# A change to a kernel

A Trainium2 kernel in raw Bass. Each change is traced through the code before it is run; then its result is given, and at the end why.

## The inputs

From the reference program:

~~~python
kernel_name = 'mk_vit_tower_cls_d1_tok_img256_r4_bac19c'
~~~

The reference program's inputs, by name, type and shape:

~~~text
x: float32 [8, 64, 128, 64]
cls_tok: float32 [1, 1, 64]
L0_tok_W: float32 [64, 1152]
L0_attn_WQ: float32 [64, 64]
L0_attn_WK: float32 [64, 64]
L0_attn_WV: float32 [64, 64]
L0_ffn_Wr: float32 [64, 8]
L0_ffn_br: float32 [8]
L0_ffn_W1: float32 [8, 64, 64]
L0_ffn_b1: float32 [8, 64]
L0_ffn_g1: float32 [8, 64]
L0_ffn_be1: float32 [8, 64]
L0_ffn_m1: float32 [8, 64]
L0_ffn_v1: float32 [8, 64]
L0_ffn_W2: float32 [8, 64, 64]
L0_ffn_b2: float32 [8, 64]
L0_ffn_g2: float32 [8, 64]
L0_ffn_be2: float32 [8, 64]
L0_ffn_m2: float32 [8, 64]
L0_ffn_v2: float32 [8, 64]
L0_ffn_Wo: float32 [8, 64, 64]
L0_ffn_bo: float32 [8, 64]
~~~

## The kernel

This version passes the check below. Parts that the changes do not touch are left out, as marked.

~~~python
from contextlib import ExitStack
import numpy as np
import concourse.bass as bass
from concourse import mybir
F32 = mybir.dt.float32
F32R = mybir.dt.float32r
ALU = mybir.AluOpType
ACT = mybir.ActivationFunctionType
AX = mybir.AxisListType.X
NB, C, T, V = 8, 64, 128, 64
D = 64
NTOK = 16
PATCH = 16
STEP = 8
S = V * NTOK
NT = S // 128
# ... lines 17 to 20 left out
CH = 512
QG = 4
# ... lines 23 to 26 left out
def dft_table():
# ... lines 28 to 36 left out
    for half in range(2):
        for r in range(4):
            out[64 * half:64 * half + 64, r] = flat[4 * half + r]
# ... lines 40 to 43 left out
def tower(nc, x, cls_tok, tok_W, WQ, WK, WV, Wr, br, W1, b1, g1, be1, m1, v1,
          W2, b2, g2, be2, m2, v2, Wo, bo, ident_in, dft_in, out):
    ctx = ExitStack()
    def sb(name, shape, dt=F32):
        return ctx.enter_context(nc.sbuf_tensor(name, shape, dt))
    def pb(name, shape, dt=F32):
        return ctx.enter_context(nc.psum_tensor(name, shape, dt))
    def sem(name):
# ... lines 52 to 70 stand in the diff
        half_m = UT
        pv = sb("pv", [128, QG, D])
        ot = sb("ot", [128, QG, D])
        E2T = sb("E2T", [128, NB, CH])
        h1 = sb("h1", [128, 2, NPAIR, CH])
        t2b = sb("t2b", [128, NPAIR, CH])
        ident = sb("ident", [128, 128])
        dft = sb("dft", [128, 5, NRI])
        Wef = sb("Wef", [128, 5, 2, D])
        A32 = sb("A32", [128, 2, D])
# ... lines 81 to 111 left out
        st = sb("st", [128, 4, NT])
# ... lines 113 to 143 left out
        O32 = [xc[:, QG * i:QG * i + QG, :] for i in range(2)]
        t2 = [(EPs[:, CH * e:CH * e + CH] if e < 4 else t2b[:, e - 4, :]) for e in range(NEXP)]
        yT = [UT, Z[:, 0:CH]]
        Sp = [pb(f"Sp{i}", [128, 2 * CH]) for i in range(2)]
        PTp = [pb(f"PTp{i}", [128, CH]) for i in range(2)]
        M0 = pb("M0", [128, CH])
        M1 = pb("M1", [128, CH])
        L1p = [[Sp[i][:, CH * c:CH * c + CH] for c in range(2)] for i in range(2)]
        L2p = [PTp[0], PTp[1]]
        ld_first, ld_w, ld_x, ld_ffn, ld_bn, st_cls = (
            sem(n) for n in "ld_first ld_w ld_x ld_ffn ld_bn st_cls".split())
        wt_copied, evn_mul, evn_sum, odd_mul, odd_sum = (
            sem(n) for n in "wt_copied evn_mul evn_sum odd_mul odd_sum".split())
        y_ready, z_done, zt_ready, h_done = (
            sem(n) for n in "y_ready z_done zt_ready h_done".split())
        n1_sum, n1_mean, n1_cent, n1_sq, n1_ss, n1_var, n1_rstd = (
            sem(n) for n in "n1_sum n1_mean n1_cent n1_sq n1_ss n1_var n1_rstd".split())
        e_done, sr_ready, sr_done, r0_done = (
            sem(n) for n in "e_done sr_ready sr_done r0_done".split())
        et_ready, et_done, g_ready, g0_done, g1_done = (
            sem(n) for n in "et_ready et_done g_ready g0_done g1_done".split())
        s_ready, max_done, negm_done, exp_done, tri_done, p_done, pt_ready, pt_done = (
            sem(n) for n in "s_ready max_done negm_done exp_done tri_done p_done pt_ready pt_done".split())
        u_ready, u_done, o_ready, p0_arg, p0_exp, p0_done, tot_done, rinv_done = (
            sem(n) for n in "u_ready u_done o_ready p0_arg p0_exp p0_done tot_done rinv_done".split())
        a0_done, ot_done, pv_done, pvs_done, h2_done = (
            sem(n) for n in "a0_done ot_done pv_done pvs_done h2_done".split())
        n2_sum, n2_mean, n2_cent, n2_sq, n2_ss, n2_var, n2_rstd = (
            sem(n) for n in "n2_sum n2_mean n2_cent n2_sq n2_ss n2_var n2_rstd".split())
        e2_done, feat_done, e2t_ready, e2t_done = (
            sem(n) for n in "e2_done feat_done e2t_ready e2t_done".split())
        passed_pool, passed_dve = (
            sem(n) for n in "passed_pool passed_dve".split())
        l1_ready, h1_done, l2_ready, t_done = (
            sem(n) for n in "l1_ready h1_done l2_ready t_done".split())
        l3_ready, y_done, tr_ready, oa_done, o_done, hw_done = (
            sem(n) for n in "l3_ready y_done tr_ready oa_done o_done hw_done".split())
        st_half = [sem(f"st_half{c}") for c in range(2)]
# ... lines 182 to 195 left out
        pool_steps, act_steps, dve_steps, pe_steps = (sem(engine) for engine in once)
        def nth(step, n):
            engine, = (steps for steps in once.values() if step in steps)
            return [0, *(place + 1 for place, name in enumerate(engine) if name == step)][max(n, 0)]
        def up_to_last(batches):
            return min(batches, NB) if isinstance(batches, int) else batches
        def at(value):
            return max(value, 0) if isinstance(value, int) else value
# ... lines 204 to 209 left out
        def chunks(t):
            if t < QG:
                return [(t, 0, t + 1)]
            return [(QG + 2 * (t - QG), 0, QG), (QG + 2 * (t - QG) + 1, QG, t - QG + 1)]
        NCH = 12
        def place(t):
            return 2 * (t % QG) + t // QG
        block = ctx.enter_context(nc.Block())
        @block.sync
        def _(sp):
            sp.dma_start(Wraw, tok_W.rearrange("d (g c) -> d g c", c=C)).then_inc(ld_first, 16)
            sp.dma_start(dft[:, :, :], dft_in.rearrange("p (r g) -> p r g", r=5)).then_inc(ld_first, 16)
            sp.dma_start(ident[:, :], ident_in).then_inc(ld_first, 16)
            for n, src in enumerate((WQ, WK, WV)):
                sp.dma_start(qkv[:, n, :], src).then_inc(ld_w, 16)
# ... lines 225 to 237 stand in the diff
            for half in range(2):
                sp.dma_start(W2f[64 * half:64 * half + 64, :, :],
                               W2.rearrange("(a s) h k -> s h a k", s=2)[half, :, :, :]).then_inc(ld_ffn, 16)
            for half in range(2):
                sp.dma_start(Wof[64 * half:64 * half + 64, :, :], Wo.rearrange("e h k -> h e k")).then_inc(ld_ffn, 16)
# ... lines 243 to 250 stand in the diff
                sp.dma_start(dst, O32[c][:, :, :]).then_inc(st_half[c], 16)
            sp.wait_ge(o_done, 1)
            sp.dma_start(out[:, 0, :], Oc[:, :]).then_inc(st_cls, 16)
            with sp.Fori(0, NB) as b:
                store(2 * b, b, 0)
                store(2 * b + 1, b, 1)
            sp.wait_ge(st_half[0], at(16 * NB))
            sp.wait_ge(st_half[1], at(16 * NB))
            sp.wait_ge(st_cls, 16)
        @block.gpsimd
        def _(pool):
# ... lines 262 to 268 left out
            pool.wait_ge(ld_first, 48)
# ... lines 270 to 274 left out
            pool.tensor_scalar(st[:, 2, 0:1], st[:, 1, 0:1], 1.0 / D, EPS_LN, ALU.mult, ALU.add).then_inc(pool_steps, 1)
            pool.wait_ge(pool_steps, nth("c_var", 1))
            pool.wait_ge(pool_steps, nth("const_set", 1))
            pool.tensor_tensor(st[:, 3, 0:1], st[:, 2, 0:1], half_m[:, 0:1], ALU.pow).then_inc(pool_steps, 1)
# ... lines 279 to 295 left out
            def ln1_rstd(b):
                pool.wait_ge(n1_ss, at(b + 1))
                pool.sem_inc(passed_pool)
                pool.tensor_scalar(st[:, 2, :], st[:, 1, :], 1.0 / D, EPS_LN, ALU.mult, ALU.add).then_inc(n1_var, 1)
                pool.wait_ge(n1_var, at(b + 1))
                pool.sem_inc(passed_pool)
                pool.tensor_tensor(st[:, 3, :], st[:, 2, :], cst[:, 8:8 + NT], ALU.pow).then_inc(n1_rstd, 1)
# ... lines 303 to 308 left out
            def add_rest(b, g):
                pool.wait_ge(a0_done, at(2 * b + g + 1))
                pool.sem_inc(passed_pool)
                pool.tensor_tensor(pv[:, :, :], bc(pz[:, 4, :], D), bct(v0B[:, :], QG), ALU.mult).then_inc(pv_done, 1)
# ... lines 313 to 316 left out
                pool.wait_ge(ot_done, at(2 * b + g + 1))
# ... lines 318 to 334 left out
            pool.wait_ge(ld_ffn, 16 * 9)
# ... lines 336 to 341 left out
            def body(b, q, first=False, last=False):
                for t in range(NT):
                    if t < NT - 1:
                        tri(b, t + 1)
                    elif not last:
                        tri(b + 1, 0)
                    if not first:
                        if t == 2:
# ... lines 350 to 359 stand in the diff
            body(0, 0, first=True)
            with pool.Fori(0, NB // 2 - 1) as j:
                body(2 * j + 1, 1)
                body(2 * j + 2, 0)
            body(NB - 1, 1, last=True)
# ... lines 365 to 375 left out
            def resid(b, c):
                hb = Hb(b, QG * c, QG)
                pool.tensor_tensor(hb, hb, wob[:, QG * c:QG * c + QG, :], ALU.add).then_inc(hw_done, 1)
# ... lines 379 to 384 left out
        def _(act):
            def copy(dst, src):
                return act.activation(dst, src, ACT.Copy)
            for n in range(3):
                act.wait_ge(pe_steps, nth("wraw_T", n + 1))
                if n < 2:
                    src = Sp[n][:, 0:CH] if n == 0 else Sp[1][:, 0:CH]
                if n == 0:
                    copy(WTe[:, :, 0:5], Sp[0][:, 0:5 * D].rearrange("p (g d) -> p d g", d=D)).then_inc(wt_copied, 1)
                elif n == 1:
                    copy(WTe[:, :, 5:10], Sp[0][:, CH:CH + 5 * D].rearrange("p (g d) -> p d g", d=D)).then_inc(wt_copied, 1)
                else:
                    copy(WTo, Sp[1][:, 0:8 * D].rearrange("p (g d) -> p d g", d=D)).then_inc(wt_copied, 1)
            act.wait_ge(pe_steps, nth("a_ready", 1))
            for i in range(2):
                copy(A32[:, i, :], M1[:, 0:D]).then_inc(act_steps, 1)
            copy(AT32[:, :], M1[0:64, D:2 * D]).then_inc(act_steps, 1)
            copy(WVT[:, :], M1[:, 2 * D:3 * D]).then_inc(act_steps, 1)
            copy(bn[:, :, :, :], M1[:, 320:360].rearrange("p (n l a) -> p n l a", n=5, l=2)).then_inc(act_steps, 1)
            act.wait_ge(dve_steps, nth("c_cent", 1))
            act.activation(e0B[:, :], c1B[:, :], ACT.Square).then_inc(act_steps, 1)
            act.wait_ge(pe_steps, nth("c_e0T", 1))
            copy(e0T[:, :], M1[0:64, 3 * D:3 * D + 128]).then_inc(act_steps, 1)
            act.wait_ge(pe_steps, nth("c_vec", 1))
            copy(ag[:, :, :], M1[:, 0:2 * D].rearrange("p (a d) -> p a d", a=2)).then_inc(act_steps, 1)
            copy(v0B[:, :], M1[:, 2 * D:3 * D]).then_inc(act_steps, 1)
            act.wait_ge(pool_steps, nth("ag_z", 1))
            for c in range(2):
                copy(agT[64 * c:64 * c + 64, 2 * c:2 * c + 2], M1[64 * c:64 * c + 64, 384:386]).then_inc(act_steps, 1)
            def z_copy(b):
                act.wait_ge(y_ready, at(b + 1))
                act.wait_ge(zt_ready, at(b))
                copy(Zv, M0[:, :].rearrange("p (n v) -> p v n", n=NTOK)).then_inc(z_done, 1)
            def h_copy(b):
                act.wait_ge(zt_ready, at(b + 1))
                copy(Hb(b).rearrange("p (c i) d -> p c i d", c=2), M0[:, :].rearrange("p (i c d) -> p c i d", c=2, d=D))\
# ... lines 421 to 434 stand in the diff
                n = 128 * (t + 1)
                act.activation(EP[:, t % 2, 0:n], Sp[t % 2][:, 0:n], ACT.Exp, bias=negm[q][:, t:t + 1],
                               scale=SCALE).then_inc(exp_done, 1)
            def pt_copy(b, t):
                for i, k0, n in chunks(t):
                    act.wait_ge(pt_ready, at(NCH * b + i + 1))
                    g, tq = t // QG, t % QG
                    if tq == 0:
                        act.wait_ge(u_ready, at(2 * (b - 1) + g + 1))
                    copy(PT[g][:, k0:k0 + n, 128 * tq:128 * tq + 128],
                         PTp[i % 2][:, 0:128 * n].rearrange("p (k q) -> p k q", q=128)).then_inc(pt_done, 1)
            def u_copy(b, g):
                act.wait_ge(u_ready, at(2 * b + g + 1))
                act.wait_ge(o_ready, at(2 * b + g))
                copy(UT[:, :], M1[:, :]).then_inc(u_done, 1)
# ... lines 450 to 452 left out
            def ln2_sq(b):
# ... lines 454 to 456 left out
                act.activation(e232[:, :, :], xc2[:, :, :], ACT.Square).then_inc(n2_sq, 1)
            def e2t_copy(b):
                act.wait_ge(e2t_ready, at(b + 1))
                copy(E2T[:, bass.ds(b, 1), :], M1[:, :].unsqueeze(1)).then_inc(e2t_done, 1)
            z_copy(0)
            h_copy(0)
            ln1_sq(0, 0)
            act.wait_ge(pe_steps, nth("bn_rows", 1))
            copy(s2B, PTp[0][:, 0:NPAIR * D]).then_inc(act_steps, 1)
            act.wait_ge(pool_steps, nth("bn_c2z", 1))
            for s, c2 in enumerate((PTp[0][:, 256:260], PTp[1][:, 256:260])):
                act.activation(negc2[:, s:NEXP:2], c2, ACT.Copy, scale=-1.0).then_inc(act_steps, 1)
# ... lines 469 to 488 stand in the diff
                            u_copy(b - 1, 1)
                        if t == 4:
                            ln2_sq(b - 1)
                        if t == 7:
                            e2t_copy(b - 1)
# ... lines 494 to 512 stand in the diff
            class_exp(b, 1)
            act.wait_ge(dve_steps, nth("k_neg", 1))
            act.activation(clsS[:, 3:4], clsS[:, 2:3], ACT.Exp).then_inc(act_steps, 1)
            ln2_sq(b)
            e2t_copy(b)
            act.wait_ge(dve_steps, nth("k_cent", 1))
            act.activation(e2c[:, :], ccx[:, :], ACT.Square).then_inc(act_steps, 1)
            act.wait_ge(pe_steps, nth("k_eT", 1))
            copy(e2cT[:, :], M1[0:64, 0:8]).then_inc(act_steps, 1)
            for c in range(2):
                act.wait_ge(pe_steps, nth("q_fT", c + 1))
                act.activation(FT[:, CH * c:CH * c + CH], Sp[0][0:64, CH * c:CH * c + CH], ACT.Copy, scale=1.0 / NB)\
                    .then_inc(act_steps, 1)
            act.wait_ge(pe_steps, nth("q_cm", 1))
            copy(f64[:, :], Sp[1][0:64, CH:CH + 128]).then_inc(act_steps, 1)
            act.wait_ge(dve_steps, nth("q_sub", 1))
            act.activation(gl9[:, :, :], gl9[:, :, :], ACT.Exp).then_inc(act_steps, 1)
            for c in range(3):
                act.wait_ge(pe_steps, nth("q_wT", c + 1))
                n = QG if c < 2 else 1
                copy(wT[:, CH * c:CH * c + 128 * n], PTp[c % 2][0:8, 0:128 * n]).then_inc(act_steps, 1)
            for i in range(NPAIR):
                act.wait_ge(pe_steps, nth("q_bc", i + 1))
                copy(WB[:, 2 * i:2 * i + 2, :], Sp[i % 2][:, :].rearrange("p (e s) -> p e s", e=2)).then_inc(act_steps, 1)
# ... lines 537 to 542 left out
            def y_copy(b, c):
                act.wait_ge(l3_ready, at(4 * b + 4))
                act.wait_ge(tr_ready, at(2 * b + c - 1))
                copy(yT[c][:, :], (M0, M1)[c][:, :]).then_inc(y_done, 1)
# ... lines 547 to 553 left out
            copy(yTc[:, :], M1[0:64, 32:40]).then_inc(act_steps, 1)
# ... lines 555 to 569 left out
        def _(dve):
            dve.wait_ge(ld_first, 48)
            dve.wait_ge(ld_w, 64)
            dve.reduce_sum(st[:, 0, 0:1], c0B[:, :], AX).then_inc(dve_steps, 1)
            dve.wait_ge(dve_steps, nth("c_sum", 1))
            dve.tensor_scalar(st[:, 0, 0:1], st[:, 0, 0:1], -1.0 / D, None, ALU.mult).then_inc(dve_steps, 1)
            dve.wait_ge(dve_steps, nth("c_mean", 1))
            dve.tensor_scalar(c1B[:, :], c0B[:, :], st[:, 0, 0:1], None, ALU.add).then_inc(dve_steps, 1)
            dve.wait_ge(wt_copied, 2)
            for r in range(5):
# ... lines 580 to 582 left out
                dve.reduce_sum(sumE[:, r, :], prE, AX).then_inc(evn_sum, 1)
                dve.wait_ge(odd_mul, at(r + 1))
                dve.reduce_sum(sumO[:, r, :], prO, AX).then_inc(odd_sum, 1)
            dve.wait_ge(evn_sum, 5)
            dve.wait_ge(odd_sum, 5)
            dve.tensor_tensor(Wef[:, :, 0, :], sumE, sumO, ALU.add).then_inc(dve_steps, 1)
            dve.tensor_tensor(Wef[:, :, 1, :], sumE, sumO, ALU.subtract).then_inc(dve_steps, 1)
            dve.wait_ge(act_steps, nth("c_sq", 1))
            dve.reduce_sum(st[:, 1, 0:1], e0B[:, :], AX).then_inc(dve_steps, 1)
            dve.wait_ge(pool_steps, nth("c_rstd", 1))
            dve.tensor_scalar(e0B[:, :], c1B[:, :], st[:, 3, 0:1], None, ALU.mult).then_inc(dve_steps, 1)
            dve.wait_ge(act_steps, nth("c_vecc", 2))
# ... lines 595 to 597 left out
            dve.reduce_sum(w00[:, :], c1B[:, :], AX).then_inc(dve_steps, 1)
            def ln1_centre(b):
                dve.wait_ge(h_done, at(b + 1))
                dve.sem_inc(passed_dve)
                dve.reduce_sum(st[:, 0, :], Hb(b), AX).then_inc(n1_sum, 1)
                dve.wait_ge(n1_sum, at(b + 1))
                dve.tensor_scalar(st[:, 0, :], st[:, 0, :], -1.0 / D, None, ALU.mult).then_inc(n1_mean, 1)
                dve.wait_ge(n1_mean, at(b + 1))
# ... lines 606 to 614 stand in the diff
                                  ALU.mult).then_inc(e_done, 1)
            def ln1_sr(b, q):
                dve.wait_ge(sr_ready, at(b + 1))
# ... lines 618 to 626 stand in the diff
                dve.wait_ge(max_done, at(8 * b + t + 1))
                dve.tensor_scalar(negm[q][:, t:t + 1], rmax[:, t:t + 1], sr[q][:, place(t), 0:1], -SCALE,
                                  ALU.max, ALU.mult).then_inc(negm_done, 1)
            def mask(b, q, t):
                dve.wait_ge(tri_done, at(8 * b + t + 1))
                dve.wait_ge(pt_ready, at(NCH * b + (chunks(t)[0][0])))
                n = 128 * (t + 1)
                dve.scalar_tensor_tensor(out=EP[:, 2, 0:n], in0=Sp[t % 2][:, 0:n], scalar=0.0, in1=EP[:, t % 2, 0:n],
                                         op0=ALU.not_equal, op1=ALU.mult,
                                         accum_out=rsum[q][:, t:t + 1]).then_inc(p_done, 1)
            def class_arg(b, q, g):
                ts = slice(QG * g, QG * g + QG)
# ... lines 639 to 641 left out
            def p0_rest(b, q, g):
                ts = slice(QG * g, QG * g + QG)
# ... lines 644 to 654 left out
            def o_norm(b, g):
                dve.wait_ge(o_ready, at(2 * b + g + 1))
                dve.wait_ge(h2_done, at(2 * b + g))
                dve.tensor_tensor(ot[:, :, :], M1[:, 0:QG * D].rearrange("p (t d) -> p t d", d=D), bc(pz[:, 3, :], D),
                                  ALU.mult).then_inc(ot_done, 1)
            def ln2_centre(b):
                dve.wait_ge(h2_done, at(2 * b + 2))
                dve.sem_inc(passed_dve)
                dve.reduce_sum(st2[:, 0, :], Hb(b), AX).then_inc(n2_sum, 1)
# ... lines 664 to 667 left out
            def ln2_ss(b):
                dve.wait_ge(n2_sq, at(b + 1))
                dve.reduce_sum(st2[:, 1, :], e232[:, :, :], AX).then_inc(n2_ss, 1)
            def ln2_e(b):
                dve.wait_ge(n2_rstd, at(b + 1))
                dve.tensor_tensor(e2tok, xc2[:, :, :].rearrange("p (c i) d -> p c i d", c=2),
                                  st2[:, 3, :].rearrange("p (c i) -> p c i", c=2).unsqueeze(3).to_broadcast([128, 2, QG, D]),
                                  ALU.mult).then_inc(e2_done, 1)
            ln1_centre(0)
# ... lines 677 to 683 stand in the diff
            def body(b, q, first=False, last=False):
                for t in range(NT):
                    if t < NT - 1:
                        smax(b, q, t + 1)
# ... lines 688 to 693 stand in the diff
                        if t == 1:
# ... lines 695 to 722 stand in the diff
                body(2 * j + 2, 0)
            body(NB - 1, 1, last=True)
            b = NB - 1
            class_arg(b, 1, 1)
# ... lines 727 to 729 left out
            dve.reduce_max(clsS[:, 0:1], PTp[0][0:8, 0:128], AX).then_inc(dve_steps, 1)
# ... lines 731 to 748 left out
            dve.reduce_sum(clsS[:, 7:8], h2c[:, :], AX).then_inc(dve_steps, 1)
# ... lines 750 to 754 left out
            dve.reduce_sum(clsS[:, 9:10], e2c[:, :], AX).then_inc(dve_steps, 1)
# ... lines 756 to 761 left out
            dve.reduce_max(gs9[:, 0, :], gl9[:, :, :], AX).then_inc(dve_steps, 1)
# ... lines 763 to 765 left out
            dve.reduce_sum(gs9[:, 1, :], gl9[:, :, :], AX).then_inc(dve_steps, 1)
# ... lines 767 to 783 left out
            dve.tensor_copy(wob[:, NT, :], PTp[1][:, 128:128 + D]).then_inc(dve_steps, 1)
# ... lines 785 to 791 left out
            def out_add(b, c):
# ... lines 793 to 796 left out
                dve.tensor_tensor(O32[c][:, :, :], y[:, :, 0, :], Hb(b, QG * c, QG), ALU.add).then_inc(oa_done, 1)
# ... lines 798 to 808 left out
            dve.tensor_tensor(Oc[:, :], M0[0:8, 0:D], h2c[:, :], ALU.add).then_inc(o_done, 1)
# ... lines 810 to 820 left out
        def _(pe):
            ON = dict(start=True, stop=True)
            pe.wait_ge(ld_first, 48)
            order = [NF * i + g for i in range(2) for g in range(0, NF, 2)] + [NF * i + g for i in range(2) for g in range(1, NF, 2)]
            for n, gidx in enumerate(order):
                bank, c0 = (Sp[0], D * n) if n < 5 else (Sp[0], CH + D * (n - 5)) if n < 10 else (Sp[1], D * (n - 10))
                for row in (0, 64):
                    ins = pe.matmul(bank[row:row + 64, c0:c0 + D], Wraw[:, gidx, :], ident[0:64, 0:64], **ON)
                if n in (4, 9, 17):
                    ins.then_inc(pe_steps, 1)
            pe.wait_ge(ld_w, 64)
            pe.wait_ge(ld_bn, 160)
            pe.transpose(M1[:, 320:360], bnr[:, :], ident[0:40, 0:40]).then_inc(pe_steps, 1)
            pe.matmul(M1[0:64, D:2 * D], qkv[:, 1, :], qkv[:, 0, :], **ON)
            for row in (0, 64):
# ... lines 836 to 857 stand in the diff
                pe.wait_ge(z_done, at(b + 1))
                for i in range(QG):
                    ins = pe.transpose(M0[:, 128 * i:128 * i + 128], Z[:, 128 * i:128 * i + 128], ident[:, :])
# ... lines 861 to 876 stand in the diff
                for i in range(QG):
                    ins = pe.matmul(Sp[0][:, 4 * i:4 * i + 4], eT[q][:, 128 * i:128 * i + 128], agT[:, :], **ON)
                ins.then_inc(sr_ready, 1)
            def score(b, q, t):
                if t == 0:
                    pe.wait_ge(sr_done, at(b + 1))
                if t < QG:
                    pe.wait_ge(g0_done, at(b + 1))
                else:
                    pe.wait_ge(g1_done, at(b + 1))
# ... lines 887 to 898 stand in the diff
                    ins.then_inc(pt_ready, 1)
# ... lines 900 to 907 stand in the diff
                    half = slice(D * (k % 2), D * (k % 2) + D)
                    ins = pe.matmul(M1[half, q0:CH], e32[q][:, place(k), :], PT[g][:, k, q0:CH],
                                    start=(k < 2), stop=(k >= nk - 2), skip_group_check=True)
                ins.then_inc(u_ready, 1)
            def o_group(b, g):
                pe.wait_ge(u_done, at(2 * b + g + 1))
                for i in range(QG):
                    rows = slice(0, D if g == 0 and i == 0 else 128)
                    ins = pe.matmul(M1[:, D * i:D * i + D], UT[rows, 128 * i:128 * i + 128], WVT[rows, :], **ON)
                ins.then_inc(o_ready, 1)
            def e2_turn(b):
                pe.wait_ge(e2_done, at(b + 1))
                for i in range(QG):
# ... lines 921 to 928 stand in the diff
            pe.wait_ge(act_steps, nth("c_e0Tc", 1))
            pe.matmul(M1[:, 0:D], e0T[:, :], AT32[:, :], **ON)
            pe.matmul(M1[:, D:2 * D], e0T[:, :], A32[0:64, 0, :], **ON)
            for c in range(2):
# ... lines 933 to 940 stand in the diff
                pe.matmul(PTp[0][64 * s:64 * s + 64, 0:NPAIR * D], onesf[:, 0:64],
                          dgs.rearrange("p (a n) -> p a n", a=NPAIR)[:, :, 64 * s:64 * s + 64], **ON)
            for c in range(2):
                for s in range(2):
# ... lines 945 to 957 stand in the diff
                ins = pe.matmul(PTp[1][0:NEXP, 0:D], c2sel[:, NEXP * e:NEXP * e + NEXP], Wof[0:64, e, :],
                                start=(e == 0), stop=(e == NEXP - 1))
            ins.then_inc(pe_steps, 1)
            def body(b, q, first=False, last=False, y_next=True):
# ... lines 962 to 1012 stand in the diff
            u_group(b, 1, 1)
            pe.transpose(PTp[0][0:8, 0:128], r0max[:, :], ident[:, :]).then_inc(pe_steps, 1)
            o_group(b, 1)
            pe.wait_ge(ot_done, at(2 * NB))
            e2_turn(b)
            pe.wait_ge(feat_done, at(NB + 1))
            for c in range(2):
                for i in range(QG):
                    t = QG * c + i
                    ins = pe.transpose(Sp[0][0:64, 128 * t:128 * t + 128], feat[:, t, :], ident[:, :])
                ins.then_inc(pe_steps, 1)
            pe.wait_ge(dve_steps, nth("k_e2", 1))
            pe.wait_ge(e2t_done, at(NB))
            pe.transpose(M1[0:64, 0:8], e2c[:, :], ident[0:8, 0:8]).then_inc(pe_steps, 1)
            pe.matmul(Sp[1][0:64, CH:CH + 128], e2c[:, :], cst[0:8, 0:1].to_broadcast([8, 128]), **ON).then_inc(pe_steps, 1)
# ... lines 1028 to 1031 left out
            pe.matmul(Sp[1][:, NEXP * NT:NEXP * NT + NEXP], f64[:, :], Wr_s[:, :], **ON).then_inc(pe_steps, 1)
# ... lines 1033 to 1055 left out
            def layer1(b, p):
                for c in range(2):
                    rows = slice(64 * c, 64 * c + 64)
                    pe.wait_ge(h1_done, at(8 * b + 2 * p + c - 3))
                    pe.matmul(L1p[p % 2][c], W1f[rows, 128 * p:128 * p + 128],
                              E2T[rows, b, :], **ON).then_inc(l1_ready, 1)
            def layer2(b, p):
                pe.wait_ge(t_done, at(8 * b + 2 * p))
                pe.wait_ge(h1_done, at(8 * b + 2 * p + 2))
                for c in range(2):
                    for s in range(2):
                        rows = slice(64 * s, 64 * s + 64)
# ... lines 1068 to 1070 left out
            def layer3(b, j):
# ... lines 1072 to 1074 left out
                for s in range(2):
                    for c in range(2):
                        rows = slice(64 * c, 64 * c + 64)
# ... lines 1078 to 1090 left out
            for p in range(NPAIR):
                pe.wait_ge(act_steps, nth("c_h1", p + 1))
                for s in range(2):
                    rows = slice(64 * s, 64 * s + 64)
# ... lines 1095 to 1098 left out
            for e in range(NEXP):
                ins = pe.matmul(M1[0:64, 32:40], Wof[0:64, e, :], t2c[:, e, :], start=(e == 0), stop=(e == NEXP - 1),
                                skip_group_check=True)
# ... lines 1102 to 1104 left out
            pe.transpose(M0[0:8, 0:64], yTc[:, :], ident[0:64, 0:64]).then_inc(pe_steps, 1)
# ... lines 1106 to 1155 left out
~~~

## The check

Each version is built for the chip and then run in the instruction-level simulator with its race detector on. The run must end, and the outputs must be finite and agree with the reference within bounds. A version can fail by a data race, a semaphore race, a deadlock, NaN or inf, wrong values, a read of memory that it has not written, or a refusal by the build. The simulator fills memory that was never written with NaN and refuses most reads of bytes that still belong to an earlier tile.

## Change 1, to the kernel above

~~~diff
--- before.py
+++ after.py
@@ -52,19 +52,21 @@
         return ctx.enter_context(nc.semaphore(name))
     with ctx:
         XW = sb("XW", [128, NPAIR * (S + 128)])
-        X = XW[:, 0:4096].rearrange("p (j r v) -> p j r v", j=16, r=4)
+        X1 = sb("X1", [128, 4096])
+        X = [x_[:, 0:4096].rearrange("p (j r v) -> p j r v", j=16, r=4) for x_ in (XW, X1)]
         WB = XW[:, 0:4096].rearrange("p (e s) -> p e s", e=NEXP)
         Z = sb("Z", [128, S])
         Zv = Z[:, 0:CH].rearrange("p (v n) -> p v n", n=NTOK)
         H = sb("H", [128, NB, NT * D])
         xc = sb("xc", [128, NT, D])
+        sq = sb("sq", [128, NT, D])
         e32 = [sb(f"e32_{i}", [128, NT, D]) for i in range(2)]
         prod = sb("prod", [128, NT, 2, D])
         xc2 = sb("xc2", [128, NT, D])
         e232 = sb("e232", [128, NT, D])
         feat = sb("feat", [128, NT, D])
         eT = [sb(f"eT{i}", [128, CH]) for i in range(2)]
-        G = sb("G", [128, S])
+        G = [sb(f"G{i}", [128, S]) for i in range(2)]
         EP = sb("EP", [128, 3, S])
         PT = [sb(f"PT{g}", [128, 4 * (g + 1), CH]) for g in range(2)]
         UT = sb("UT", [128, CH])
@@ -225,13 +227,14 @@
             sp.dma_start(c0B[:, :], cls_tok[0, :, :].to_broadcast([128, D])).then_inc(ld_w, 16)
             for n, src in enumerate((g1, g2, v1, v2, b1, b2, m1, m2, be1, be2)):
                 sp.dma_start(bnr[NPAIR * n:NPAIR * n + NPAIR, :], src.rearrange("(a s) k -> a (s k)", s=2)).then_inc(ld_bn, 16)
-            def load_x(b):
-                sp.wait_ge(y_ready, at(b))
+            def load_x(b, q):
+                sp.wait_ge(y_ready, at(b - 1))
                 for half in range(2):
                     src = x[bass.ds(b, 1), :, :, :].rearrange("a c (j h r) v -> (a c) j h (r v)", h=2, r=4)
-                    sp.dma_start(X[64 * half:64 * half + 64, :, :, :].rearrange("p j r v -> p j (r v)"),
+                    sp.dma_start(X[q][64 * half:64 * half + 64, :, :, :].rearrange("p j r v -> p j (r v)"),
                                  src[:, :, half, :]).then_inc(ld_x, 16)
-            load_x(0)
+            load_x(0, 0)
+            load_x(1, 1)
             for half in range(2):
                 sp.dma_start(W1f[64 * half:64 * half + 64, :].rearrange("p (e h) -> p e h", e=NEXP),
                                W1.rearrange("e d h -> d e h")).then_inc(ld_ffn, 16)
@@ -243,8 +246,9 @@
             sp.dma_start(Wr_s[:, :], Wr).then_inc(ld_ffn, 16)
             sp.dma_start(bo_s[:, :], bo).then_inc(ld_ffn, 16)
             sp.dma_start(brB[:, :], br.rearrange("(a e) -> a e", a=1).to_broadcast([128, NEXP])).then_inc(ld_ffn, 16)
-            with sp.Fori(1, NB) as b:
-                load_x(b)
+            with sp.Fori(1, NB // 2) as j:
+                load_x(2 * j, 0)
+                load_x(2 * j + 1, 1)
             def store(k, b, c):
                 sp.wait_ge(o_done, at(k + 2))
                 dst = out[bass.ds(b, 1), 1 + CH * c:1 + CH * (c + 1), :].rearrange("a (t p) d -> p (a t) d", p=128)
@@ -350,10 +354,10 @@
                             add_rest(b - 1, 1)
                         if t == 5:
                             ln2_rstd(b - 1)
-                        if t == 6:
+                        if t == 7:
                             ln2_feat(b - 1)
                     if not last:
-                        if t == 4:
+                        if t == 1:
                             ln1_rstd(b + 1)
                     if t == 6:
                         add_rest(b, 0)
@@ -421,14 +425,14 @@
                     .then_inc(h_done, 1)
             def ln1_sq(b, q):
                 act.wait_ge(n1_cent, at(b + 1))
-                act.wait_ge(u_ready, at(2 * (b - 1)))
-                act.activation(e32[q][:, :, :], xc[:, :, :], ACT.Square).then_inc(n1_sq, 1)
+                act.activation(sq[:, :, :], xc[:, :, :], ACT.Square).then_inc(n1_sq, 1)
             def et_copy(b, q):
                 act.wait_ge(et_ready, at(b + 1))
-                copy(eT[q][:, :], M0[:, :]).then_inc(et_done, 1)
-            def g_left(b):
+                copy(eT[q][:, :], M1[:, :]).then_inc(et_done, 1)
+            def g_copy(b, q):
                 act.wait_ge(g_ready, at(b + 1))
-                copy(G[:, 0:CH], M0[:, :]).then_inc(g0_done, 1)
+                copy(G[q][:, CH:S], PTp[0][:, :]).then_inc(g1_done, 1)
+                copy(G[q][:, 0:CH], M1[:, :]).then_inc(g0_done, 1)
             def expo(b, q, t):
                 act.wait_ge(negm_done, at(8 * b + t + 1))
                 act.wait_ge(p_done, at(8 * b + t - 1))
@@ -469,20 +473,30 @@
             for s, c2 in enumerate((PTp[0][0:64, 256:260], PTp[1][0:64, 256:260])):
                 copy(c2sel[:, (NEXP + 1) * s::2 * (NEXP + 1)], c2).then_inc(act_steps, 1)
             et_copy(0, 0)
-            g_left(0)
+            g_copy(0, 0)
+            z_copy(1)
             expo(0, 0, 0)
-            def body(b, q, first=False, last=False):
+            h_copy(1)
+            def body(b, q, first=False, last=False, y_next=True):
                 for t in range(NT):
                     if t > 0:
                         pt_copy(b, t - 1)
                     elif not first:
                         pt_copy(b - 1, NT - 1)
-                    if t == 6 and not last:
+                    if t == 3 and not last:
                         et_copy(b + 1, 1 - q)
+                    if t == 4 and not last:
+                        g_copy(b + 1, 1 - q)
+                    if t == 7 and y_next:
+                        z_copy(b + 2)
                     if t < NT - 1:
                         expo(b, q, t + 1)
                     elif not last:
                         expo(b + 1, 1 - q, 0)
+                    if t == 7 and y_next:
+                        h_copy(b + 2)
+                    if t == 0 and not last:
+                        ln1_sq(b + 1, 1 - q)
                     if not first:
                         if t == 1:
                             class_exp(b - 1, 1)
@@ -494,19 +508,13 @@
                     if t == 5:
                         class_exp(b, 0)
                         u_copy(b, 0)
-                    if not last:
-                        if t == 2:
-                            z_copy(b + 1)
-                            h_copy(b + 1)
-                        if t == 3:
-                            ln1_sq(b + 1, 1 - q)
-                        if t == 6:
-                            g_left(b + 1)
             body(0, 0, first=True)
-            with act.Fori(0, NB // 2 - 1) as j:
+            with act.Fori(0, NB // 2 - 2) as j:
                 body(2 * j + 1, 1)
                 body(2 * j + 2, 0)
-            body(NB - 1, 1, last=True)
+            body(NB - 3, 1)
+            body(NB - 2, 0, y_next=False)
+            body(NB - 1, 1, last=True, y_next=False)
             b = NB - 1
             pt_copy(b, NT - 1)
             u_copy(b, 1)
@@ -606,9 +614,10 @@
                 dve.tensor_tensor(xc[:, :, :], Hb(b), bc(st[:, 0, :], D), ALU.add).then_inc(n1_cent, 1)
             def ln1_ss(b, q):
                 dve.wait_ge(n1_sq, at(b + 1))
-                dve.reduce_sum(st[:, 1, :], e32[q][:, :, :], AX).then_inc(n1_ss, 1)
+                dve.reduce_sum(st[:, 1, :], sq[:, :, :], AX).then_inc(n1_ss, 1)
             def ln1_e(b, q):
                 dve.wait_ge(n1_rstd, at(b + 1))
+                dve.wait_ge(u_ready, at(2 * (b - 1)))
                 dve.tensor_tensor(e32[q][:, :, :].rearrange("p (i c) d -> p c i d", c=2),
                                   xc[:, :, :].rearrange("p (c i) d -> p c i d", c=2),
                                   st[:, 3, :].rearrange("p (c i) -> p c i", c=2).unsqueeze(3).to_broadcast([128, 2, QG, D]),
@@ -618,9 +627,6 @@
                 dve.tensor_copy(sr[q][:, :, :], Sp[0][:, 0:2 * NT].rearrange("p (t s) -> p t s", s=2)).then_inc(sr_done, 1)
                 dve.wait_ge(sr_done, at(b + 1))
                 dve.reduce_max(r0max[:, bass.ds(b, 1)], sr[q][:, :, 1], AX).then_inc(r0_done, 1)
-            def g_right(b):
-                dve.wait_ge(g_ready, at(b + 1))
-                dve.tensor_copy(G[:, CH:S], M1[:, :]).then_inc(g1_done, 1)
             def smax(b, q, t):
                 dve.wait_ge(s_ready, at(8 * b + t + 1))
                 dve.reduce_max(rmax[:, t:t + 1], Sp[t % 2][:, :], AX).then_inc(max_done, 1)
@@ -677,7 +683,6 @@
             ln1_ss(0, 0)
             ln1_e(0, 0)
             ln1_sr(0, 0)
-            g_right(0)
             smax(0, 0, 0)
             dve.wait_ge(pe_steps, nth("bn_c2wo", 1))
             dve.tensor_tensor(bo_s[:, :], PTp[1][0:NEXP, 0:D], bo_s[:, :], ALU.add).then_inc(dve_steps, 1)
@@ -688,6 +693,15 @@
                     elif not last:
                         smax(b + 1, 1 - q, 0)
                     mask(b, q, t)
+                    if not last:
+                        if t == 0:
+                            ln1_centre(b + 1)
+                        if t == 1:
+                            ln1_ss(b + 1, 1 - q)
+                        if t == 2:
+                            ln1_e(b + 1, 1 - q)
+                        if t == 6:
+                            ln1_sr(b + 1, 1 - q)
                     if not first:
                         if t == 0:
                             class_arg(b - 1, 1 - q, 1)
@@ -695,28 +709,18 @@
                             p0_rest(b - 1, 1 - q, 1)
                         if t == 2:
                             o_norm(b - 1, 1)
-                        if t == 4:
+                        if t == 3:
                             ln2_centre(b - 1)
                         if t == 5:
                             ln2_ss(b - 1)
-                        if t == 6:
-                            ln2_e(b - 1)
                     if t == 4:
                         class_arg(b, q, 0)
                     if t == 5:
                         p0_rest(b, q, 0)
                     if t == 6:
                         o_norm(b, 0)
-                    if not last:
-                        if t == 3:
-                            ln1_centre(b + 1)
-                        if t == 4:
-                            ln1_ss(b + 1, 1 - q)
-                        if t == 5:
-                            ln1_e(b + 1, 1 - q)
-                        if t == 6:
-                            ln1_sr(b + 1, 1 - q)
-                            g_right(b + 1)
+                    if t == 6 and not first:
+                        ln2_e(b - 1)
             body(0, 0, first=True)
             with dve.Fori(0, NB // 2 - 1) as j:
                 body(2 * j + 1, 1)
@@ -836,22 +840,21 @@
                 pe.matmul(M1[row:row + 64, 0:D], qkv[:, 0, :], qkv[:, 1, :], **ON)
                 ins = pe.matmul(M1[row:row + 64, 2 * D:3 * D], qkv[:, 2, :], ident[0:64, 0:64], **ON)
             ins.then_inc(pe_steps, 1)
-            def y_part(b, part):
-                if part == 0:
+            def y_piece(b, q, n):
+                if n == 0:
                     pe.wait_ge(ld_x, at(32 * b + 32))
-                    pe.wait_ge(g0_done, at(b))
-                for r in range(2 * part % 4, 2 * part % 4 + 2):
+                    pe.wait_ge(h_done, at(b))
+                for c in range(2):
+                    vs = slice(32 * c, 32 * c + 32)
+                    if n < 4:
+                        pe.matmul(M0[64 * c:64 * c + 64, :], Wef[:, n, 0, :], X[q][:, :, n, vs],
+                                  start=(n == 0), stop=False, skip_group_check=True)
+                    else:
+                        pe.matmul(M0[64 * c:64 * c + 64, 0:CH - 32], Wef[:, n - 4, 1, :], X[q][:, 1:16, n - 4, vs],
+                                  start=False, stop=False, skip_group_check=True)
+                if n == 7:
                     for c in range(2):
-                        vs = slice(32 * c, 32 * c + 32)
-                        if part < 2:
-                            pe.matmul(M0[64 * c:64 * c + 64, :], Wef[:, r, 0, :], X[:, :, r, vs],
-                                      start=(r == 0), stop=False, skip_group_check=True)
-                        else:
-                            pe.matmul(M0[64 * c:64 * c + 64, 0:CH - 32], Wef[:, r, 1, :], X[:, 1:16, r, vs],
-                                      start=False, stop=False, skip_group_check=True)
-                if part == 3:
-                    for c in range(2):
-                        ins = pe.matmul(M0[64 * c:64 * c + 64, CH - 32:CH], Wef[:, 4, 1, :], X[:, 15, 3, 32 * c:32 * c + 32],
+                        ins = pe.matmul(M0[64 * c:64 * c + 64, CH - 32:CH], Wef[:, 4, 1, :], X[q][:, 15, 3, 32 * c:32 * c + 32],
                                         start=False, stop=True, skip_group_check=True)
                     ins.then_inc(y_ready, 1)
             def z_turn(b):
@@ -861,16 +864,16 @@
                 ins.then_inc(zt_ready, 1)
             def e_turn(b, q):
                 pe.wait_ge(e_done, at(b + 1))
-                pe.wait_ge(h_done, at(b + 1))
+                pe.wait_ge(ot_done, at(2 * (b - 1)))
                 for i in range(QG):
-                    ins = pe.transpose(M0[:, 128 * i:128 * i + 128], e32[q][:, 2 * i:2 * i + 2, :], ident[:, :])
+                    ins = pe.transpose(M1[:, 128 * i:128 * i + 128], e32[q][:, 2 * i:2 * i + 2, :], ident[:, :])
                 ins.then_inc(et_ready, 1)
             def g_pair(b, q):
                 pe.wait_ge(et_done, at(b + 1))
-                pe.wait_ge(ot_done, at(2 * b - 1))
+                pe.wait_ge(pt_done, at(NCH * (b - 1) + 3))
                 for c in range(2):
                     rows = slice(64 * c, 64 * c + 64)
-                    ins = pe.matmul((M0, M1)[c][:, :], A32[rows, :, :], eT[q][rows, :], **ON)
+                    ins = pe.matmul((M1, PTp[0])[c][:, :], A32[rows, :, :], eT[q][rows, :], **ON)
                 ins.then_inc(g_ready, 1)
             def sr_turn(b, q):
                 pe.wait_ge(p_done, at(8 * b - 1))
@@ -887,12 +890,14 @@
                 pe.wait_ge(p_done, at(8 * b + t - 1))
                 for c in range(2):
                     rows = slice(64 * c, 64 * c + 64)
-                    ins = pe.matmul(Sp[t % 2][:, CH * c:CH * c + CH], G[rows, 128 * t:128 * t + 128], eT[q][rows, :], **ON)
+                    ins = pe.matmul(Sp[t % 2][:, CH * c:CH * c + CH], G[q][rows, 128 * t:128 * t + 128], eT[q][rows, :], **ON)
                 ins.then_inc(s_ready, 1)
             def p_turn(b, t):
                 for i, k0, n in chunks(t):
                     pe.wait_ge(p_done, at(8 * b + t + 1))
                     pe.wait_ge(pt_done, at(NCH * b + i - 1))
+                    if i == QG:
+                        pe.wait_ge(g1_done, up_to_last(b + 2))
                     for k in range(n):
                         ins = pe.transpose(PTp[i % 2][:, 128 * k:128 * k + 128],
                                            EP[:, 2, 128 * (k0 + k):128 * (k0 + k) + 128], ident[:, :])
@@ -900,8 +905,10 @@
             def u_group(b, q, g):
                 pe.wait_ge(pt_done, at(NCH * b + (NCH if g else QG)))
                 pe.wait_ge(ot_done, at(2 * b + g))
-                if g == 1:
-                    pe.wait_ge(g1_done, up_to_last(b + 2))
+                if g == 0:
+                    pe.wait_ge(g0_done, up_to_last(b + 2))
+                else:
+                    pe.wait_ge(e2t_done, at(b))
                 nk = QG * (g + 1)
                 for k in range(nk):
                     q0 = 128 * max(0, k - QG * g)
@@ -921,8 +928,8 @@
                     ins = pe.transpose(M1[:, 128 * i:128 * i + 128], e232[:, 2 * i:2 * i + 2, :], ident[:, :])
                 ins.then_inc(e2t_ready, 1)
             pe.wait_ge(dve_steps, nth("wef_done", 2))
-            y_part(0, 0)
-            y_part(0, 1)
+            for n in range(4):
+                y_piece(0, 0, n)
             pe.wait_ge(dve_steps, nth("c_e0", 1))
             pe.wait_ge(act_steps, nth("bn_Tc", 1))
             pe.transpose(M1[0:64, 3 * D:3 * D + 128], e0B[:, :], ident[:, :]).then_inc(pe_steps, 1)
@@ -933,8 +940,8 @@
                 pe.matmul(M1[64 * c:64 * c + 64, 384:385], AT32[:, :], e0T[:, 0:1], **ON)
             pe.matmul(M1[:, 385:386], A32[0:64, :, :], e0T[:, 0:1], **ON)
             pe.matmul(M1[:, 2 * D:3 * D], e0T[:, :], WVT[0:64, :], **ON).then_inc(pe_steps, 1)
-            y_part(0, 2)
-            y_part(0, 3)
+            for n in range(4, 8):
+                y_piece(0, 0, n)
             z_turn(0)
             pe.wait_ge(pool_steps, nth("bn_diag", 1))
             for s in range(2):
@@ -945,13 +952,16 @@
                     rows = slice(64 * s, 64 * s + 64)
                     ins = pe.matmul(PTp[s][64 * c:64 * c + 64, 256:260], ident[rows, rows], bn_c[rows, 1, :], **ON)
             ins.then_inc(pe_steps, 1)
+            for n in range(8):
+                y_piece(1, 1, n)
+            pe.wait_ge(act_steps, nth("c_vecc", 2))
+            pe.wait_ge(act_steps, nth("c_ag", 2))
             e_turn(0, 0)
-            pe.wait_ge(act_steps, nth("c_vecc", 2))
             g_pair(0, 0)
-            pe.wait_ge(act_steps, nth("c_ag", 2))
             sr_turn(0, 0)
             score(0, 0, 0)
             score(0, 0, 1)
+            z_turn(1)
             pe.wait_ge(ld_ffn, 16 * 9)
             pe.wait_ge(act_steps, nth("bn_c2", 2))
             for e in range(NEXP):
@@ -962,51 +972,40 @@
                 for t in range(NT):
                     if t < NT - 2:
                         score(b, q, t + 2)
+                    if not last:
+                        if t == 3:
+                            e_turn(b + 1, 1 - q)
+                        if t == 6:
+                            sr_turn(b + 1, 1 - q)
                     p_turn(b, t)
-                    if t == 1 and not first:
-                        o_group(b - 1, 1)
+                    if t >= NT - 2 and not last:
+                        score(b + 1, 1 - q, t - (NT - 2))
+                    if not first:
+                        if t == 0:
+                            u_group(b - 1, 1 - q, 1)
+                        if t == 1:
+                            o_group(b - 1, 1)
                     if t == 5:
                         o_group(b, 0)
-                    if not last:
-                        if t == 0:
-                            if first:
-                                y_part(b + 1, 0)
-                                y_part(b + 1, 1)
-                            y_part(b + 1, 2)
-                        if t == 1:
-                            y_part(b + 1, 3)
-                        if t == 2:
-                            z_turn(b + 1)
-                        if t == 5:
-                            e_turn(b + 1, 1 - q)
-                        if t == 6:
-                            g_pair(b + 1, 1 - q)
-                            sr_turn(b + 1, 1 - q)
-                        if t >= NT - 2:
-                            score(b + 1, 1 - q, t - (NT - 2))
-                    if t == 0 and not first:
-                        u_group(b - 1, 1 - q, 1)
+                    if y_next:
+                        for n in ((), (0, 1), (2, 3), (4,), (5,), (6,), (7,), ())[t]:
+                            y_piece(b + 2, q, n)
+                        if t == 7:
+                            z_turn(b + 2)
+                    if t == 3 and not last:
+                        g_pair(b + 1, 1 - q)
                     if t == 4:
                         u_group(b, q, 0)
                     if t == 7 and not first:
-                        e2_turn_after(b - 1)
-                        if not last and y_next:
-                            y_part(b + 2, 0)
-                            y_part(b + 2, 1)
-                    if t == 7 and first:
-                        y_part(b + 2, 0)
-                        y_part(b + 2, 1)
-            def e2_turn_after(b):
-                pe.wait_ge(ot_done, at(2 * b + 3))
-                pe.wait_ge(g1_done, up_to_last(b + 3))
-                e2_turn(b)
+                        pe.wait_ge(ot_done, at(2 * b + 1))
+                        e2_turn(b - 1)
             body(0, 0, first=True)
             with pe.Fori(0, NB // 2 - 2) as j:
                 body(2 * j + 1, 1)
                 body(2 * j + 2, 0)
             body(NB - 3, 1)
             body(NB - 2, 0, y_next=False)
-            body(NB - 1, 1, last=True)
+            body(NB - 1, 1, last=True, y_next=False)
             b = NB - 1
             pe.wait_ge(r0_done, at(NB))
             pe.wait_ge(pt_done, at(NCH * b + NCH))
~~~

### Trace

1. Hunks in order.
 - Buffers: `X` becomes two buffers (XW, X1); `sq` is added; `G` becomes a pair.
 - SP: `load_x(b, q)` waits `y_ready` at b-1, and two loads are issued up front, all on `ld_x`.
 - Pool: `ln2_feat` moves to t=7, `ln1_rstd` to t=1.
 - ACT: `ln1_sq` writes `sq`; `et_copy` reads M1; `g_copy` reads PTp[0] and M1; z/h copies run for b+2.
 - DVE: LN1 moves to t=0..2, `ln1_e` gains a `u_ready` wait, `g_right` goes, LN2 moves.
 - PE: `y_piece`, `e_turn` into M1, `g_pair` into M1/PTp[0], new waits in `p_turn`/`u_group`, a reordered body.

2. Space: growth is 16 KiB (X1) + 2 KiB (`sq`) + 4 KiB (second G) per partition. Lines 81 to 111 are partly left out, so no total can be formed.

3. Overwriting X. `load_x(2, 0)` waits `y_ready` >= 1, raised by the last matmul of y for b=0, the previous reader of X[0]. `load_x(3, 1)` waits 2, after b=1. In general b waits b-1, which is the end of y(b-2), the same parity. The write-after-read side closes there. `WB` aliases XW, but its copies wait on `q_bc` in the tail.

4. Reading X. `pe.wait_ge(ld_x, at(32 * b + 32))` is the only guard. Each `load_x` issues two DMAs of +16. Before the change, `load_x(1)` waited `y_ready` >= 1, which followed the wait for `ld_x` >= 32, so only one load was ever in flight and each wait was for everything issued.
 Now `load_x(0, 0)` waits `y_ready` >= -1 (clamped to 0) and `load_x(1, 1)` waits 0; both pass at once. Four DMAs, 64 increments, are in flight on `ld_x`, while `y_piece(0, 0, 0)` waits for 32. Can 32 be met by the wrong ones? The Trainium skill's DMA page says completion is not FIFO per issuing engine, and that two DMAs in flight sharing a semaphore can satisfy a wait before the earlier has landed. Some of X[0]'s increments plus some of X1's can give 32, with part of X[0] still unwritten.
 Does another wait order them? PE's earlier `ld_first`, `ld_w` and `ld_bn` waits concern other DMAs, issued earlier; none holds back the issue of `load_x(1)`. Nothing orders the second load's increments after the wait. This stays open as a fault.

5. A middle trip: j=2 issues load 4 after `y_ready` >= 3 and load 5 after `y_ready` >= 4. When y(2) raises 3, load 3 may still be in flight while load 4 starts; PE's wait for load 3 is `ld_x` >= 128. Load 4's increments can help meet it. The fault therefore repeats in steady state. The other partial-use semaphore, `st_half`, is one per half; `ld_first`, `ld_w`, `ld_bn` and `ld_ffn` are awaited at 48, 64, 160 and 144, their full totals.

6. M0: `y_piece(b+2)` waits `h_done` >= b+2, so `h_copy(b+1)` has read M0. Prologue `y_piece(1, 1, 0)` waits `h_done` >= 1. `z_turn(1)` waits `z_done` >= 2, and ACT's `z_copy(1)` precedes `expo(0,0,0)`. Closed, with no cycle: PE issues score(0,0) before `z_turn(1)`.

7. M1 in body b. `u_group(b-1,1)` at t=0, `o_group` at t=1, `o_norm(b-1,1)` on DVE at t=2 raises `ot_done` to 2b; `e_turn(b+1)` at t=3 waits exactly `2 * (b + 1 - 1)` = 2b. `et_copy` then lets `g_pair` overwrite M1; `u_group(b,0)` waits `g0_done` >= b+2. At t=7 `e2_turn(b-1)` waits `ot_done` >= 2b+1. The next `u_group(b,1)` waits `e2t_done` >= b. The last trip, b=7, clamps `g0_done` to 8 and closes.

8. PTp[0] in body b: `g_pair(b+1)` waits `pt_done` >= 12b+3, so chunk 2, the last user of PTp[0], has been copied; chunk 3 is PTp[1]. Chunk 4 goes to PTp[0] and waits `g1_done` >= b+2. In the prologue the clamped `pt_done` wait is 0; does `g_pair(0,0)` overwrite the batch-norm columns too soon? It waits `et_done` >= 1, and ACT issues `et_copy(0, 0)` after `s2B`, `negc2` and `c2sel`; ACT is strict FIFO by the TensorE page. Chunk 0 of b=0 waits `p_done`, which descends from `expo(0,0,0)`, issued after `g_copy(0, 0)`. No separate fault is shown.

9. Cycles. In body b: DVE `ln1_centre` t=0, ACT `ln1_sq` after expo(1), DVE `ln1_ss` t=1, Pool `ln1_rstd` t=1 after tri(2), DVE `ln1_e` t=2 (`u_ready` >= 2b comes from PE t=0), PE `e_turn` t=3, ACT `et_copy` t=3, PE `g_pair` end of t=3, ACT `g_copy` t=4, PE chunk 4. At t=6, `sr_turn` waits `p_done` >= 8b+7, given by mask(6), which precedes `ln1_sr` on DVE. At t=7, `z_copy` needs piece 7 from PE t=6. `h_copy` needs `z_turn` later in PE t=7, which needs only exp 7 from ACT t=6. Every wait looks backward.

10. `sq` is first written by `ln1_sq(0, 0)` before `ln1_ss` waits `n1_sq`. G[1-q] was last read by the scores of b-1, before body b's `p_turn` chain reaches `g_copy(b+1)`. Operands stay PSUM to SBUF on ACT. These close.

11. Weighing: the bank moves are consistently guarded; the `ld_x` fault does not close. Overlapping loads on one counter let different increments meet `ld_x` >= 32, already at the first trip, whichever DMA lands first. The same gap makes the read of X unordered with its DMA write, but the ambiguous semaphore wait is its root and is met first. The forecast is failure by a semaphore race on `ld_x`; a simulator that finishes same-queue DMAs strictly in order is the only way out.

Verdict before the run: it fails with a semaphore race (chance of passing: 12 in 100).

### Result

The version failed with a semaphore race.

~~~text
SemaphoreRace: PE (I-2315) waits for semaphore $102 ld_x >= 32, which can be met by SP (I-70) (incremented it to 16), SP (I-71) (incremented it to 32) and also by SP (I-73) (incremented it to 48), SP (I-74) (incremented it to 64): on hardware the wait may pass after either.
~~~

## Trying a fix

Steps 4 and 5 found this fault. PE (I-2315) is the `ld_x` >= 32 wait of `y_piece(0, 0, 0)`; SP (I-70) and (I-71) are the two halves of `load_x(0, 0)`, and SP (I-73) and (I-74) those of `load_x(1, 1)`. Each X buffer needs its own counter.

~~~diff
--- before.py
+++ after.py
@@ -182,4 +182,5 @@
             sem(n) for n in "l3_ready y_done tr_ready oa_done o_done hw_done".split())
         st_half = [sem(f"st_half{c}") for c in range(2)]
+        ld_xq = [ld_x, sem("ld_x1")]
         once = {
             "pool_steps": """const_set const_set const_set const_set ag_z c_var c_rstd bn_var bn_m bn_rstd bn_scale bn_ms bn_shift
@@ -233,5 +234,5 @@
                     src = x[bass.ds(b, 1), :, :, :].rearrange("a c (j h r) v -> (a c) j h (r v)", h=2, r=4)
                     sp.dma_start(X[q][64 * half:64 * half + 64, :, :, :].rearrange("p j r v -> p j (r v)"),
-                                 src[:, :, half, :]).then_inc(ld_x, 16)
+                                 src[:, :, half, :]).then_inc(ld_xq[q], 16)
             load_x(0, 0)
             load_x(1, 1)
@@ -843,5 +844,5 @@
             def y_piece(b, q, n):
                 if n == 0:
-                    pe.wait_ge(ld_x, at(32 * b + 32))
+                    pe.wait_ge(ld_xq[q], at(16 * b + 32 - 16 * q))
                     pe.wait_ge(h_done, at(b))
                 for c in range(2):
~~~

Batches 0, 2, 4, 6 wait for 32, 64, 96, 128 on `ld_x`, and batches 1, 3, 5, 7 for the same counts on `ld_x1`. The next load of a buffer waits for `y_ready` of the batch that last read it, hence after PE's wait on that counter. Both buffers can still load at once. One more semaphore is needed; the remaining risk is a use of `ld_x` in left-out lines, or a PSUM hazard that this race hid. Chance of passing: 83 in 100.

The patched version passed the check.

The run confirms that one counter per X buffer clears the race and that no second fault showed behind it in the simulator; the patched version was not run on a chip. The patch cures the fault and keeps both loads in flight, giving up only one more semaphore. No other printed place needs the same mending. The caution about left-out uses of `ld_x` met no failure.

## Why change 1 failed

The rule that decides the case is on the Trainium skill's DMA page: one semaphore per in-flight slot, because completion is not FIFO per issuing engine. Before the change, `load_x(b)` waited for `y_ready` >= b, so a load was issued only after the previous one had been awaited and consumed. On a chip, the shared counter could let PE read X before it has landed; that was not run.

The trace in hindsight. The forecast was right, and step 4 decided it: nothing orders the second load's increments after PE's wait for the first load, or after the increments that this wait counts. Step 5's extension to later trips follows from the printed waits, but the failing run stopped at the first trip and does not test it. The last step's way out, a simulator that finishes "same-queue DMAs strictly in order", did not apply: the checker objects to the possibility. The patched version keeps the M0, M1 and PTp[0] scheme of steps 6 to 8, which supports those closings in the simulator. Step 2 formed no total, resting on left-out lines. Step 9 is too narrow where it says that `z_turn` at t=7 "needs only exp 7 from ACT t=6": `z_turn(b + 2)` also waits for `z_done` from `z_copy(b + 2)`, and `p_turn(b, 7)` ahead of it on PE waits for `pt_done` from `pt_copy(b, 6)`. Both stand before `h_copy` in ACT's t=7, so there is still no cycle.

To carry over. When a change double-buffers a DMA target and lets two loads be in flight, check whether their completions share a counter: a wait for part of what is outstanding can be met by the wrong load. Give each buffer that is awaited by itself its own semaphore, wait for the full total, or order the later load's increments after the wait or after the increments that it counts.
